# A change to a kernel

A Trainium2 kernel in raw Bass. Each change is traced through the code before it is run; then its result is given, and at the end why.

## The inputs

From the reference program:

~~~python
kernel_name = 'mk_perceiver_d1_seqx_r4_670a15'
~~~

The reference program's inputs, by name, type and shape:

~~~text
x: float32 [4, 256, 256]
ctx_1024: float32 [4, 4096, 256]
L0_xattn_w1_w: float32 [256, 256]
L0_xattn_w1_b: float32 [256]
L0_xattn_w2_w: float32 [256, 512]
L0_xattn_w2_b: float32 [256]
L0_attn_q_w: float32 [256, 256]
L0_attn_q_b: float32 [256]
L0_attn_k_w: float32 [256, 256]
L0_attn_k_b: float32 [256]
L0_attn_v_w: float32 [256, 256]
L0_attn_v_b: float32 [256]
L0_attn_o_w: float32 [256, 256]
L0_attn_o_b: float32 [256]
L0_ffn_gate_w: float32 [8, 256]
L0_ffn_wg: float32 [8, 1024, 256]
L0_ffn_wu: float32 [8, 1024, 256]
L0_ffn_wd: float32 [8, 256, 1024]
~~~

## The kernel

This version passes the check below. Parts that the changes do not touch are left out, as marked.

~~~python
import concourse.bass as bass
from concourse import mybir
from contextlib import ExitStack
F32 = mybir.dt.float32
F32R = mybir.dt.float32r
I32 = mybir.dt.int32
ALU = mybir.AluOpType
ACT = mybir.ActivationFunctionType
X_AXIS = mybir.AxisListType.X
P = 128
BATCH, NTOK, D = 4, 256, 256
KEYS = 4096
TOK = BATCH * NTOK
TILES = TOK // P
TPB = NTOK // P
DUOS = TILES // 2
DC = D // P
KT = KEYS // P
BANK = 512
TPG = BANK // P
CHUNKS = KEYS // BANK
PIECES = KEYS // BANK
PAIR = 2
PAIRS = KT // PAIR
HEADS, DH, WIN = 16, 16, 64
HPC = P // DH
SEEN = [P, P + WIN]
KEY0 = [0, P - WIN]
UNITS = [(t, hc) for t in range(2) for hc in range(DC)]
GROUPS = [HPC * (t + 1) // 4 for t, _ in UNITS]
GROUP0 = [sum(GROUPS[:u]) for u in range(len(UNITS))]
E, INNER, TOPK = 8, 1024, 2
IC = INNER // P
MAT = D * INNER // P
NMAT = 3
MATGROUPS = MAT // BANK
SLOT_TILES = (TOK * TOPK + E * (P - 1)) // P
SLOTS = SLOT_TILES * P
ROW = D + 2
RESULTS = TOK * TOPK
WARM = 8
EPS = 1e-5
LOWEST = -3.0e38
MASKED = -1.0e30
FIRST = 1
EPB = E // BATCH
PPB = EPB * NMAT
GPB = PPB * MATGROUPS
BESIDE = 2
WAITING = BESIDE * CHUNKS // MATGROUPS
GPB_ACT = GPB - MATGROUPS
def perceiver(nc, x, ctx, w1_w, w1_b, w2_w, w2_b, q_w, q_b, k_w, k_b, v_w, v_b, o_w, o_b,
              gate_w, wg, wu, wd, out):
    stack = ExitStack()
    with stack:
        def sb(name, cols, dt=F32):
            return stack.enter_context(nc.sbuf_tensor(name, [P, cols], dt))
        def sem(name):
            return stack.enter_context(nc.semaphore(name))
        wt_dram = nc.dram_tensor("turned_weights", [E, P, NMAT * MAT], F32).ap()
        xg_dram = nc.dram_tensor("rows_by_expert", [SLOTS, ROW], F32).ap()
        y_dram = nc.dram_tensor("results_by_token", [RESULTS + P, D], F32).ap()
# ... lines 63 to 65 left out
        def cut(region, widths):
            at, parts = 0, []
            for w in widths:
                parts.append(region[:, at:at + w])
                at += w
            assert at <= region.shape[1], (at, region.shape)
            return parts
# ... lines 73 to 82 left out
        qT, kT, x2nT = [r.rearrange("p (c n) -> p c n", c=DC) for r in (qT_f, kT_f, x2nT_f)]
        v_tok = v_f.rearrange("p (t d) -> p t d", t=TILES)
# ... lines 85 to 107 left out
        def two_parts(name, cols):
            return [stack.enter_context(nc.sbuf_tensor(f"{name}_{part}", [P, cols], F32R)) for part in ("high", "low")]
# ... lines 110 to 120 left out
        vwT = sb("vwT", DC * D)[:, :].rearrange("p (c n) -> p c n", c=DC)
# ... lines 122 to 128 left out
        earlier = sb("earlier", P)
# ... lines 130 to 134 left out
        vbr = sb("vb_rows", D)
# ... lines 136 to 169 left out
        before = sb("chosen_before", TILES * E)[:, :].rearrange("p (t e) -> p t e", t=TILES)
# ... lines 171 to 179 left out
        psum = stack.enter_context(nc.psum_tensor("psum", [P, 8 * BANK], F32))
        bank = [psum[:, n * BANK:(n + 1) * BANK] for n in range(8)]
# ... lines 182 to 190 left out
        dve_step = sem("dve_step")
        var_ready, sd_ready, xn_ready = sem("var_ready"), sem("sd_ready"), sem("xn_ready")
        setup_done, setup_act, setup_dve = sem("setup_done"), sem("setup_act"), sem("setup_dve")
# ... lines 194 to 201 left out
        w_turned, w_out, waiting_out = sem("w_turned"), sem("w_out"), sem("waiting_out")
        oT_ready = sem("oT_ready")
        fused_done, x1_ready = sem("fused_done"), sem("x1_ready")
        p2_done, proj_done, p2_act, p2_dve = sem("p2_done"), sem("proj_done"), sem("p2_act"), sem("p2_dve")
        zeroed = sem("zeroed")
        q_ready, v_ready = sem("q_ready"), sem("v_ready")
        local_done, row_max, bias_ready, local_exp = sem("local_done"), sem("row_max"), sem("bias_ready"), sem("local_exp")
# ... lines 209 to 245 left out
        N_CONST = 12
# ... lines 247 to 256 left out
            def load_ctx(b, n, quarters):
                src = ctx[bass.ds(b, 1)].rearrange("a (p t) d -> p (a t) d", p=P)
                for q in quarters:
                    t = slice(q * KT // 4, (q + 1) * KT // 4)
                    sp.dma_start(ctx_sb[n][:, t, :], src[:, t, :]).then_inc(ctx_loaded[n][q], 16)
            def load_piece(b, k):
                e = b * EPB + k // NMAT
                m = k % NMAT
                if m < 2:
                    src = (wg, wu)[m][bass.ds(e, 1)].rearrange("a (c p) n -> p (a c) n", p=P)
                    dst = w_nat[k % 2].rearrange("p (c n) -> p c n", c=IC)
                else:
                    src = wd[bass.ds(e, 1)].rearrange("a (c p) n -> p (a c) n", p=P)
                    dst = w_nat[k % 2].rearrange("p (c n) -> p c n", c=DC)
                sp.dma_start(dst, src).then_inc(w_loaded[k % 2], 16)
            def store_piece(b, k):
                e = b * EPB + k // NMAT
                m = k % NMAT
                if k == WAITING:
                    sp.wait_ge(waiting_out, b * MATGROUPS + MATGROUPS)
                else:
                    sp.wait_ge(w_out, b * GPB_ACT + (k + 1 - (k > WAITING)) * MATGROUPS + FIRST)
                sp.dma_start(wt_dram[bass.ds(e, 1), :, m * MAT:(m + 1) * MAT].rearrange("a p n -> p (a n)"),
                             w_turn[k % 2]).then_inc(w_stored[k % 2], 16)
# ... lines 281 to 305 left out
            def expert_rows(j):
                e = sp.value_load(owner[0:1, bass.ds(j, 1)], min_val=0, max_val=E - 1)
                return wt_dram[bass.ds(e, 1), :, :].rearrange("a p n -> p (a n)")
            def load_rows(j, n, waits):
                if waits:
                    sp.wait_ge(xgT_ready, j - 1)
                sp.dma_start(xg[n], xg_dram[bass.ds(j * P, P), :]).then_inc(xg_loaded[n], 16)
            def load_up(j, n, waits):
                rows = expert_rows(j)
                if waits:
                    sp.wait_ge(low_ready, (j - 1) * 4)
                sp.dma_start(w_up[n], rows[:, 0:2 * MAT]).then_inc(up_loaded[n], 16)
            def load_down(j, n, waits):
                rows = expert_rows(j)
                if waits:
                    sp.wait_ge(y_done, j - 1)
                sp.dma_start(w_down[n], rows[:, 2 * MAT:3 * MAT]).then_inc(down_loaded[n], 16)
# ... lines 323 to 356 left out
        def _(pool):
# ... lines 358 to 412 left out
            for n in range(2):
                pool.wait_ge(w_stored[n], 16 * E * NMAT // 2 + FIRST)
            nc.gpsimd.memset(v_own_f, 0.0).then_inc(zeroed, 1)
            for hc in range(DC):
                nc.gpsimd.memset(local[DC + hc][:, :, 0:KEY0[1]], 0.0).then_inc(zeroed, 1)
            pool.dma_start(xg_dram.rearrange("(t p) d -> p t d", p=P),
                           no_row[:, :].rearrange("p (a d) -> p a d", a=1).broadcast_to([P, SLOT_TILES, ROW])).then_inc(zero_stored, 16)
            pool.wait_ge(p2_act, 4 + DC)
            def local_queries(b, u):
                t, hc = UNITS[u]
                src = qT[:, hc, bass.ds(b * NTOK + t * P, P)].rearrange("p (a n) -> p a n", a=1).broadcast_to([P, HPC, P])
                own = head_rows[:, :].rearrange("p (h a) -> p h a", a=1).broadcast_to([P, HPC, P])
                nc.gpsimd.tensor_tensor(q_own[u % 2], src, own, ALU.mult).then_inc(q_ready, 1)
            def local_norm(b, u):
                t = UNITS[u][0]
                pool.wait_ge(inv_ready, b * len(UNITS) + u + 1)
                part = local[u][:, :, KEY0[t]:KEY0[t] + SEEN[t]]
                nc.gpsimd.tensor_tensor(part, part, hinv[:, u, :].rearrange("p (h a) -> p h a", a=1).broadcast_to([P, HPC, SEEN[t]]),
                                        ALU.mult).then_inc(normed, 1)
            def local_batch(b, more):
                for u in range(len(UNITS)):
                    if u < 3 or more:
                        local_norm(b if u < 3 else b + 1, (u + 1) % 4)
                    if u < 1 or more:
                        pool.wait_ge(local_done, b * len(UNITS) + u + 2 + FIRST)
                        local_queries(b if u < 1 else b + 1, (u + 3) % 4)
            local_queries(0, 0)
# ... lines 440 to 442 left out
            local_queries(0, 2)
            pool.wait_ge(p2_act, 4 + 3 * DC)
            with pool.Fori(0, BATCH - 1) as b:
                local_batch(b, True)
            local_batch(BATCH - 1, False)
            pool.wait_ge(localpv_done, BATCH * len(UNITS) + FIRST)
            for n in range(TOPK):
                nc.gpsimd.iota(rows[n][:, :, D + 1], pattern=[[P * TOPK, TILES]], base=n, channel_multiplier=TOPK,
# ... lines 451 to 460 left out
            def store_results(j, n, before):
                pool.wait_ge(y_ready, j + 1)
                if before is not None:
                    pool.wait_ge(y_stored[1 - n], before)
                if j is not 0:
                    pool.wait_ge(paused, j)
                nc.gpsimd.tensor_tensor(pool_pause[:, 0:1], zeros[:, 0:1], zeros[:, 0:1], ALU.add).then_inc(paused, 1)
                pool.indirect_dma_start(
                    out=y_dram, out_offset=bass.IndirectOffsetOnAxis(ap=target[n][:, :], axis=0),
                    in_=yt[n], in_offset=None).then_inc(y_stored[n], 16)
# ... lines 471 to 477 left out
        def _(act):
            def deviation(k, s):
                two = slice(2 * s, 2 * s + 2)
                act.wait_ge(var_ready, k * DUOS + s + 1)
                nc.scalar.activation(sd[:, two], mv[:, two, 1], ACT.Sqrt, bias=eps_c[:, :]).then_inc(sd_ready, 1)
            def turned_norm(k, dst, banks, done, at, out):
                deviation(k, 0)
                for s in range(DUOS):
                    if s + 1 < DUOS:
                        deviation(k, s + 1)
                    act.wait_ge(done, at + s)
                    copy(dst[:, :, 2 * s * P:(2 * s + 2) * P], bank[banks[s]].rearrange("p (c n) -> p c n", c=DC)).then_inc(out, 1)
            def copy(dst, src):
                return nc.scalar.activation(dst, src, ACT.Copy)
# ... lines 492 to 509 left out
            with act.Fori(0, BATCH // 2) as i:
                for n in range(2):
                    b = i * 2 + n
                    def expert_out(g):
                        k = g // MATGROUPS
                        if g % MATGROUPS == 0:
                            act.wait_ge(w_stored[k % 2], b * (16 * PPB // 2) + 16 * (k // 2) + FIRST)
                        act.wait_ge(w_turned, b * GPB + g + 1 + FIRST)
                        copy(w_turn[k % 2][:, (g % MATGROUPS) * BANK:(g % MATGROUPS + 1) * BANK], bank[4 + g % 2]).then_inc(w_out, 1)
                    def ctx_out(ch):
                        for c in range(DC):
                            act.wait_ge(ctx_turned, b * (CHUNKS * DC) + (ch * DC + c + 1))
                            if c == 0 and ch < 2:
                                act.wait_ge(pv_done, b * PAIRS + FIRST)
                            elif c == 0:
                                act.wait_ge(scores_done, b * (CHUNKS * TPB) + (ch - 1) * TPB + FIRST)
                            copy(ctxT_hi[:, ch % 2, c, :], bank[c]).then_inc(ctxT_high, 1)
                    def probs(k):
                        for t in range(TPB):
                            part = scores[t][:, k * (KEYS // PIECES):(k + 1) * (KEYS // PIECES)]
                            nc.scalar.activation(part, part, ACT.Exp, bias=nmax[:, t:t + 1],
                                                 accum_out=lpart[:, t, k:k + 1]).then_inc(exp_done, 1)
                    def values_high(g):
                        if g >= 4:
                            act.wait_ge(pv_done, b * PAIRS + g - 3 + FIRST)
                        copy(val_hi[:, g % 4], ctx_sb[n][:, g * PAIR:(g + 1) * PAIR, :]).then_inc(val_high[1], 1)
                    ctx_out(0)
                    for ch in range(CHUNKS):
                        if ch + 1 < CHUNKS:
                            ctx_out(ch + 1)
                        for g in range(BESIDE * ch, BESIDE * (ch + 1)):
                            expert_out(g)
                    act.wait_ge(max_ready, b * TPB + TPB)
                    act.wait_ge(x1_ready, b + FIRST)
                    probs(0)
                    values_high(1)
                    probs(1)
                    for g in range(PAIRS):
                        act.wait_ge(probs_turned, b * PAIRS + g + 1 + FIRST)
                        act.wait_ge(pv_done, b * PAIRS + max(g - 1, 0) + FIRST)
                        copy(pT_hi[:, g % 2], bank[g % 2].rearrange("p (k n) -> p k n", k=PAIR)).then_inc(probsT_high, 1)
                        if g % 2 == 0 and g // 2 + 2 < PIECES:
                            probs(g // 2 + 2)
                        elif g % 2 == 1 and g + 2 < PAIRS:
                            values_high(g + 2)
                    for g in range(BESIDE * CHUNKS + MATGROUPS, GPB):
                        expert_out(g)
            turned_norm(1, x2nT, range(DUOS), p2_done, 1, p2_act)
            act.wait_ge(biases_loaded, 16 * len(biases))
            for s in range(4 * DC):
                act.wait_ge(proj_done, s + 1)
                half, (dst, bias), c = s // (2 * DC), ((qT, qbc), (kT, kbc))[s // DC % 2], s % DC
                nc.scalar.activation(dst[:, c, half * BANK:(half + 1) * BANK], bank[(4 + s) % 8], ACT.Identity,
                                     bias=bias[:, c:c + 1]).then_inc(p2_act, 1)
            def local_softmax(b, u):
                t = UNITS[u][0]
                act.wait_ge(bias_ready, b * len(UNITS) + u + 1)
                for h in range(HPC):
                    part = local[u][:, h, KEY0[t]:KEY0[t] + SEEN[t]]
                    last = nc.scalar.activation(part, part, ACT.Exp, bias=hbias[:, u, h:h + 1], scale=float(DH) ** -0.5,
                                                accum_out=hsum[:, u, h:h + 1])
                last.then_inc(local_exp, 1)
            def local_batch(b, more):
                for u in range(len(UNITS)):
                    if u < 2 or more:
                        local_softmax(b if u < 2 else b + 1, (u + 2) % 4)
# ... lines 576 to 587 left out
            def group_of(n, g):
                return w_up[n].rearrange("p (m c n) -> p m c n", m=2, c=DC)[:, g // 2, :, g % 2 * BANK:(g % 2 + 1) * BANK]
            def high(n, g):
                copy(w_hi[:, g % 3], group_of(n, g)).then_inc(high_ready, 1)
            def tile_step(j, n, first=False, last=False):
# ... lines 593 to 601 left out
                if not last:
                    act.wait_ge(up_loaded[1 - n], (j + 1 + n) * 8 + 8 if n else (j + 2) * 8)
                    act.wait_ge(u_done, j * 2 + 2)
                    for g in range(3):
                        high(1 - n, g)
            def tile_hidT(j, n):
                for half in range(2):
                    act.wait_ge(hid_turned, j * 2 + half + 1)
                    copy(hidT[n][:, half * BANK:(half + 1) * BANK], bank[4 + half]).then_inc(hidT_ready, 1)
# ... lines 611 to 621 left out
        def _(dve):
            step = [0]
            def then(ins):
                step[0] += 1
                ins.then_inc(dve_step, 1)
                dve.wait_ge(dve_step, step[0])
            def statistics(k, s):
                two = range(2 * s, 2 * s + 2)
                for t in two:
                    last = nc.vector.bn_stats(bn[:, t, :], xr[:, t, :])
                then(last)
                for t in two:
                    last = nc.vector.bn_aggr(mv[:, t, :], bn[:, t, :])
                last.then_inc(var_ready, 1)
            def normalise(k, s, dst):
                two = slice(2 * s, 2 * s + 2)
                dve.wait_ge(sd_ready, k * DUOS + s + 1)
                then(nc.vector.reciprocal(rstd[:, two], sd[:, two]))
                for t in range(2 * s, 2 * s + 2):
                    nc.vector.tensor_scalar(dst[:, t, :], xr[:, t, :], mv[:, t, 0:1], rstd[:, t:t + 1],
                                            ALU.subtract, ALU.mult).then_inc(xn_ready, 1)
            def layer_norm(k, dst, before):
                for s in range(DUOS):
                    before(s)
                    statistics(k, s)
                    if s > 0:
                        normalise(k, s - 1, dst)
                normalise(k, DUOS - 1, dst)
            layer_norm(0, xn, lambda s: dve.wait_ge(x_loaded[s], 16))
            for s in range(4):
# ... lines 652 to 656 left out
                nc.vector.tensor_tensor(part, part, b2r[:, :].rearrange("p (a d) -> p a d", a=1).broadcast_to([P, 2, D]),
                                        ALU.add).then_inc(setup_dve, 1)
            step_at = step[0]
            PER = 2
            with dve.Fori(0, BATCH // 2) as i:
                for n in range(2):
                    b = i * 2 + n
                    def then_b(ins, k):
                        ins.then_inc(dve_step, 1)
                        dve.wait_ge(dve_step, b * PER + (step_at + k))
                    def ctx_low(ch):
                        for c in range(DC):
                            dve.wait_ge(ctxT_high, b * (CHUNKS * DC) + (ch * DC + c + 1))
                            nc.vector.tensor_tensor(ctxT_lo[:, ch % 2, c, :], bank[c], ctxT_hi[:, ch % 2, c, :].bitcast(F32),
                                                    ALU.subtract).then_inc(ctxT_ready, 1)
# ... lines 672 to 688 left out
                    def waiting_piece(g):
                        if g == 0:
                            dve.wait_ge(w_stored[WAITING % 2], b * (16 * PPB // 2) + 16 * (WAITING // 2) + FIRST)
                        at = WAITING * MATGROUPS + g
                        dve.wait_ge(w_turned, b * GPB + at + 1 + FIRST)
                        nc.vector.tensor_copy(w_turn[WAITING % 2][:, g * BANK:(g + 1) * BANK], bank[4 + at % 2]).then_inc(waiting_out, 1)
                    def values_low(g):
                        dve.wait_ge(val_high[g % 2], b * (PAIRS // 2) + g // 2 + 1)
                        nc.vector.tensor_tensor(val_lo[:, g % 4], ctx_sb[n][:, g * PAIR:(g + 1) * PAIR, :], val_hi[:, g % 4].bitcast(F32),
                                                ALU.subtract).then_inc(val_ready, 1)
                    def probs_low(g):
                        dve.wait_ge(probsT_high, b * PAIRS + g + 1)
                        nc.vector.tensor_tensor(pT_lo[:, g % 2], bank[g % 2].rearrange("p (k n) -> p k n", k=PAIR), pT_hi[:, g % 2].bitcast(F32),
                                                ALU.subtract).then_inc(probsT_ready, 1)
# ... lines 703 to 712 left out
                    dve.wait_ge(exp_done, b * (TPB * PIECES) + TPB * PIECES)
                    then_b(nc.vector.tensor_reduce(lsum[:, :], lpart, axis=X_AXIS, op=ALU.add), 1)
                    then_b(nc.vector.reciprocal(linv[:, :], lsum[:, :]), 2)
                    dve.wait_ge(pv_done, b * PAIRS + PAIRS + FIRST)
# ... lines 717 to 720 left out
                    for t in range(TPB):
                        part = xr[:, bass.ds(b * TPB + t, 1), :].rearrange("p a d -> p (a d)")
                        last = nc.vector.scalar_tensor_tensor(out=part, in0=bank[6][:, t * D:(t + 1) * D], scalar=linv[:, t:t + 1], in1=part,
                                                              op0=ALU.mult, op1=ALU.add)
                    last.then_inc(x1_ready, 1)
            step[0] += BATCH * PER
            dve.wait_ge(x1_ready, BATCH + FIRST)
            dve.wait_ge(probs_turned, BATCH * PAIRS + FIRST)
            layer_norm(1, x2n, lambda s: None)
            dve.wait_ge(xn_ready, 2 * TILES)
            dve.wait_ge(biases_loaded, 16 * len(biases))
            then(nc.vector.tensor_tensor(xr, xr, obr[:, :].rearrange("p (a d) -> p a d", a=1).broadcast_to([P, TILES, D]), ALU.add))
            for s in range(4):
                dve.wait_ge(proj_done, 4 * DC + s + 1)
                nc.vector.tensor_tensor(v_tok[:, 2 * s:2 * s + 2, :], bank[(4 + 4 * DC + s) % 8].rearrange("p (t d) -> p t d", t=2),
                                        vbr[:, :].rearrange("p (a d) -> p a d", a=1).broadcast_to([P, 2, D]),
                                        ALU.add).then_inc(p2_dve, 1)
            dve.wait_ge(p2_dve, 4)
            dve.wait_ge(zeroed, 1 + DC)
            def local_values(b):
                dve.wait_ge(localpv_done, b * len(UNITS) + FIRST)
                for t in range(TPB):
                    dst = v_own[:, t].rearrange("p c (h n) -> p (c h) n", h=HPC)[:, :, 0:DH]
                    last = nc.vector.tensor_copy(dst, v_tok[:, bass.ds(b * TPB + t, 1), :].rearrange("p a (h n) -> p (a h) n", n=DH))
                last.then_inc(v_ready, 1)
            def local_max(b, u):
                t = UNITS[u][0]
                dve.wait_ge(local_done, b * len(UNITS) + u + 1 + FIRST)
                wide = P if t == 0 else NTOK
                nc.vector.memset(pause[:, 0:1], 0.0)
                for h in range(HPC):
                    at = (u * HPC * P if t == 0 else 0) + h * wide
                    last = nc.vector.tensor_tensor_reduce(
                        out=local[u][:, h, KEY0[t]:KEY0[t] + SEEN[t]], in0=psum[:, at:at + SEEN[t]], in1=mask[t][:, :],
                        scale=1.0, scalar=LOWEST, op0=ALU.add, op1=ALU.max, accum_out=hmax[:, u, h:h + 1])
                last.then_inc(row_max, 1)
                dve.wait_ge(row_max, b * len(UNITS) + u + 1 + FIRST)
                nc.vector.tensor_scalar(hbias[:, u, :], hmax[:, u, :], -float(DH) ** -0.5, None, ALU.mult).then_inc(bias_ready, 1)
            def local_inv(b, u):
                dve.wait_ge(local_exp, b * len(UNITS) + u + 1)
                nc.vector.reciprocal(hinv[:, u, :], hsum[:, u, :]).then_inc(inv_ready, 1)
            def local_evict(b, u, groups):
                for g in groups:
                    at = GROUP0[u] + g
                    dve.wait_ge(local_turned, b * sum(GROUPS) + at + 1 + FIRST)
                    nc.vector.tensor_copy(pT[:, at % 4], bank[4 + at % 2].rearrange("p (k n) -> p k n", k=TPG)).then_inc(localT_ready, 1)
            def local_out(b, u):
                t, hc = UNITS[u]
                dve.wait_ge(localpv_done, b * len(UNITS) + u + 1 + FIRST)
                nc.vector.tensor_copy(headsT[:, hc, bass.ds(b * NTOK + t * P, P)], bank[6 + u % 2][:, 0:P]).then_inc(heads_ready, 1)
            def local_batch(b, more):
                for u in range(len(UNITS)):
                    local_evict(b, u, range(2))
                    if u < 3 or more:
                        local_inv(b if u < 3 else b + 1, (u + 1) % 4)
                    if u < 2 or more:
                        local_max(b if u < 2 else b + 1, (u + 2) % 4)
                    local_evict(b, u, range(2, GROUPS[u]))
                    local_out(b, u)
                if more:
                    local_values(b + 1)
            local_values(0)
            local_max(0, 0)
            local_max(0, 1)
            local_inv(0, 0)
            with dve.Fori(0, BATCH - 1) as b:
                local_batch(b, True)
            local_batch(BATCH - 1, False)
            def output(s):
                dve.wait_ge(p2c_done, s + 1)
                part = xr[:, 2 * s:2 * s + 2, :]
                then(nc.vector.tensor_tensor(part, part, bank[s].rearrange("p (t d) -> p t d", t=2), ALU.add))
            layer_norm(2, x3n, output)
            dve.wait_ge(p3_done, 5)
            then(nc.vector.tensor_copy(lo, bank[4][:, 0:TILES * E].rearrange("p (t e) -> p t e", t=TILES)))
            def over_e(col):
                return col.rearrange("p (t a) -> p t a", a=1).broadcast_to([P, TILES, E])
            then(nc.vector.tensor_reduce(lmax[:, :], lo, axis=X_AXIS, op=ALU.max))
            nc.vector.tensor_tensor(ex, lo, over_e(lmax[:, :]), ALU.subtract).then_inc(lm_ready, 1)
            other = lo.rearrange("p t (a f) -> p t a f", a=1).broadcast_to([P, TILES, E, E])
            own = lo.rearrange("p t (e a) -> p t e a", a=1).broadcast_to([P, TILES, E, E])
            nc.vector.tensor_tensor(above, other, own, ALU.is_gt)
            then(nc.vector.tensor_tensor(ties, other, own, ALU.is_equal))
            flat = "p t e f -> p t (e f)"
            low = lower_i.rearrange("p e f -> p (e f)").rearrange("p (a n) -> p a n", a=1).broadcast_to([P, TILES, E * E])
            then(nc.vector.tensor_tensor(ties.rearrange(flat), ties.rearrange(flat), low, ALU.mult))
            then(nc.vector.tensor_tensor(above.rearrange(flat), above.rearrange(flat), ties.rearrange(flat), ALU.add))
            then(nc.vector.tensor_reduce(place, above, axis=X_AXIS, op=ALU.add))
            nc.vector.tensor_scalar(chosen, place, float(TOPK) - 0.5, None, ALU.is_lt).then_inc(chosen_ready, 1)
# ... lines 810 to 813 left out
            nc.vector.tensor_reduce(before, above, axis=X_AXIS, op=ALU.add)
            nc.vector.tensor_reduce(csum[:, :], chosen.rearrange("p t e -> p e t"), axis=X_AXIS, op=ALU.add).then_inc(sums_ready, 1)
            for n in range(TOPK):
                nc.vector.tensor_scalar(nth[n], place, float(n), None, ALU.is_equal)
# ... lines 818 to 846 left out
            def tile_xgT(j, n):
                dve.wait_ge(xg_turned, j + 1)
                nc.vector.tensor_copy(way[n][:, :], xg[n][:, D:ROW])
                nc.vector.tensor_copy(xgT_hi[:, n], bank[7][:, 0:DC * P]).then_inc(xgT_high, 1)
                dve.wait_ge(xgT_high, j + 1)
                nc.vector.tensor_tensor(xgT_lo[:, n], bank[7][:, 0:DC * P], xgT_hi[:, n].bitcast(F32), ALU.subtract).then_inc(xgT_ready, 1)
            def low(n, g, count):
                dve.wait_ge(high_ready, count)
                whole = w_up[n].rearrange("p (m c n) -> p m c n", m=2, c=DC)[:, g // 2, :, g % 2 * BANK:(g % 2 + 1) * BANK]
                nc.vector.tensor_tensor(w_lo[:, g % 3], whole, w_hi[:, g % 3].bitcast(F32), ALU.subtract).then_inc(low_ready, 1)
            def tile_hid(j, n):
                for half in range(2):
                    dve.wait_ge(silu_ready, j * 2 + half + 1)
                    dve.wait_ge(u_done, j * 2 + half + 1)
                    cols = slice(half * BANK, (half + 1) * BANK)
                    last = nc.vector.tensor_tensor(hid[n][:, cols], silu[n][:, cols], bank[2 + half], ALU.mult)
                last.then_inc(hid_ready, 1)
            def tile_way(j, n, again):
                if again is not None:
                    dve.wait_ge(y_stored[n], again)
                nc.vector.tensor_copy(weight[n][:, :], way[n][:, 0:1])
                return nc.vector.tensor_copy(target[n][:, :], way[n][:, 1:2])
            def tile_y(j, n):
                dve.wait_ge(y_done, j + 1)
                nc.vector.tensor_scalar(yt[n], bank[6][:, 0:D], weight[n][:, 0:1], None, ALU.mult).then_inc(y_ready, 1)
            def tile_step(j, n, fresh=False, last=False):
                if j is not 0:
                    tile_way(j - 1, 1 - n, None if fresh else (j - 2 + n) * 8)
                low(n, 3, j * 4 + 4)
                tile_hid(j, n)
                if not last:
                    tile_xgT(j + 1, 1 - n)
                    for g in range(3):
                        low(1 - n, g, (j + 1) * 4 + g + 1)
                if j is not 0:
                    tile_y(j - 1, 1 - n)
# ... lines 883 to 894 left out
            for t in range(TILES):
                dve.wait_ge(y_loaded[t], 16)
                then(nc.vector.tensor_tensor(x3n[:, t, :], y_of[:, t, 0, :], y_of[:, t, 1, :], ALU.add))
                nc.vector.tensor_tensor(x3n[:, t, :], x3n[:, t, :], xr[:, t, :], ALU.add).then_inc(out_ready, 1)
        @block.tensor
        def _(pe):
            def turn(dst, src):
                return nc.tensor.transpose(dst, src, ident[0:src.shape[0], 0:src.shape[0]])
            def turn_two(k, s, src, dst):
                pe.wait_ge(xn_ready, k * TILES + 2 * s + 2)
                for c in range(DC):
                    for t in range(2):
                        last = turn(dst[:, (c * 2 + t) * P:(c * 2 + t + 1) * P], src[:, 2 * s + t, c * P:(c + 1) * P])
                return last
# ... lines 909 to 912 left out
            def turn_weight(nat, width, f0, s):
                w = nat.rearrange("p (c n) -> p c n", c=DC)
                for f in range(2):
                    for o in range(DC):
                        last = turn(bank[s][:, (f * DC + o) * P:(f * DC + o + 1) * P], w[:, o, (f0 + f) * P:(f0 + f + 1) * P])
                return last
# ... lines 919 to 924 left out
            for s in range(4):
                kc, half = s // 2, s % 2
                for c in range(DC):
                    last = nc.tensor.matmul(bank[(2, 7, 0, 1)[s]], w1T[:, c, kc * P:(kc + 1) * P], xnT[:, c, half * BANK:(half + 1) * BANK],
                                            start=c == 0, stop=c == DC - 1)
                last.then_inc(setup_done, 1)
            for s in range(4):
                for t in range(2):
                    for c in range(DC):
                        last = nc.tensor.matmul(bank[3 + s][:, t * D:(t + 1) * D], xnT[:, c, (2 * s + t) * P:(2 * s + t + 1) * P],
                                                w2T[:, c, :], start=c == 0, stop=c == DC - 1)
                last.then_inc(setup_done, 1)
            pe.wait_ge(small_loaded, 16 * 4)
            pe.wait_ge(setup_act, 9)
            for s, nat in enumerate((q_nat, k_nat, v_nat, o_nat)):
                if s >= 2:
                    pe.wait_ge(setup_dve, s - 1)
                turn_weight(nat, D, 0, (2, 7, 3, 4)[s]).then_inc(setup_done, 1)
            pe.wait_ge(setup_act, 15)
            with pe.Fori(0, BATCH // 2) as i:
                for n in range(2):
                    b = i * 2 + n
                    def turn_ctx(ch):
                        if ch % 2 == 0:
                            pe.wait_ge(ctx_loaded[n][ch // 2], i * 16 + 16)
                        for c in range(DC):
                            if ch == 0:
                                pe.wait_ge(probsT_ready, b * PAIRS + FIRST)
                            else:
                                pe.wait_ge(ctxT_ready, b * (CHUNKS * DC) + (ch - 1) * DC + c + 1)
                            for k in range(TPG):
                                last = turn(bank[c][:, k * P:(k + 1) * P], ctx_sb[n][:, ch * TPG + k, c * P:(c + 1) * P])
                            last.then_inc(ctx_turned, 1)
                    def score(ch):
                        if ch == 0:
                            pe.wait_ge(queries_ready, b + 1)
                        pe.wait_ge(ctxT_ready, b * (CHUNKS * DC) + (ch + 1) * DC)
                        for t in range(TPB):
                            pe.wait_ge(scores_out, b * (TPB * CHUNKS) + max(ch - 1, 0) * TPB + (t + 1 if ch else 0) + FIRST)
                            for c in range(DC):
                                for m, (q, k) in enumerate(((bf_lo, ctxT_hi), (bf_hi, ctxT_lo), (bf_hi, ctxT_hi))):
                                    last = nc.tensor.matmul(bank[2 + t], q[:, n, c, t * P:(t + 1) * P], k[:, ch % 2, c, :],
                                                            start=c == 0 and m == 0, stop=c == DC - 1 and m == 2)
                            last.then_inc(scores_done, 1)
                    def turn_expert(g):
                        k, gq = g // MATGROUPS, g % MATGROUPS
                        if gq == 0:
                            pe.wait_ge(w_loaded[k % 2], b * (16 * PPB // 2) + 16 * (k // 2 + 1))
                        if 0 <= g - 2 - WAITING * MATGROUPS < MATGROUPS:
                            pe.wait_ge(waiting_out, b * MATGROUPS + g - 1 - WAITING * MATGROUPS)
                        else:
                            pe.wait_ge(w_out, b * GPB_ACT + max(g - 1 - (MATGROUPS if g > WAITING * MATGROUPS + 2 else 0), 0) + FIRST)
                        for q in range(TPG):
                            if k % NMAT < 2:
                                src = w_nat[k % 2].rearrange("p (c n) -> p c n", c=IC)[:, TPG * (gq % 2) + q, (gq // 2) * P:(gq // 2 + 1) * P]
                            else:
                                ic = 2 * gq + q // 2
                                src = w_nat[k % 2].rearrange("p (c n) -> p c n", c=DC)[:, q % 2, ic * P:(ic + 1) * P]
                            last = turn(bank[4 + g % 2][:, q * P:(q + 1) * P], src)
                        last.then_inc(w_turned, 1)
                    turn_ctx(0)
                    for ch in range(CHUNKS):
                        if ch + 1 < CHUNKS:
                            turn_ctx(ch + 1)
                        score(ch)
                        for g in range(BESIDE * ch, BESIDE * (ch + 1)):
                            turn_expert(g)
                    for g in range(WAITING * MATGROUPS, (WAITING + 1) * MATGROUPS):
                        turn_expert(g)
                    def turn_probs(g):
                        if g % 2 == 0:
                            pe.wait_ge(exp_done, b * (TPB * PIECES) + (g // 2 + 1) * TPB)
                        if g < 2:
                            pe.wait_ge(ctxT_ready, b * (CHUNKS * DC) + CHUNKS * DC)
                        else:
                            pe.wait_ge(probsT_ready, b * PAIRS + g - 1 + FIRST)
                        for k in range(PAIR):
                            for t in range(TPB):
                                at = k * NTOK + t * P
                                last = turn(bank[g % 2][:, at:at + P], scores[t][:, (g * PAIR + k) * P:(g * PAIR + k + 1) * P])
                        last.then_inc(probs_turned, 1)
                    def weigh(g):
                        pe.wait_ge(val_ready, b * PAIRS + g + 1)
                        pe.wait_ge(probsT_ready, b * PAIRS + g + 1 + FIRST)
                        if g == 0:
                            pe.wait_ge(x1_ready, b + FIRST)
                        for k in range(PAIR):
                            for c in range(DC):
                                for m, (v, p) in enumerate(((val_lo, pT_hi), (val_hi, pT_lo), (val_hi, pT_hi))):
                                    last = nc.tensor.matmul(bank[6 + c][:, 0:NTOK], v[:, g % 4, k, c * P:(c + 1) * P], p[:, g % 2, k, :],
                                                            start=g == 0 and k == 0 and m == 0,
                                                            stop=g == PAIRS - 1 and k == PAIR - 1 and m == 2)
                        last.then_inc(pv_done, 1)
# ... lines 1018 to 1025 left out
                    for t in range(TPB):
                        for c in range(DC):
                            last = nc.tensor.matmul(bank[6][:, t * D:(t + 1) * D], oT[:, c, t * P:(t + 1) * P], w2T[:, DC + c, :],
                                                    start=c == 0, stop=c == DC - 1)
                    last.then_inc(fused_done, 1)
            pe.wait_ge(x1_ready, BATCH + FIRST)
            pe.wait_ge(w_out, BATCH * GPB_ACT + FIRST)
            def project(s):
                half, w, hc = s // (2 * DC), (qwT, kwT)[s // DC % 2], s % DC
                if s >= 4:
                    pe.wait_ge(p2_act, s - 3)
                for c in range(DC):
                    last = nc.tensor.matmul(bank[(4 + s) % 8], w[:, c, hc * P:(hc + 1) * P], x2nT[:, c, half * BANK:(half + 1) * BANK],
                                            start=c == 0, stop=c == DC - 1)
                last.then_inc(proj_done, 1)
            for s in range(DUOS):
                turn_two(1, s, x2n, bank[s]).then_inc(p2_done, 1)
                if s >= 1:
                    pe.wait_ge(p2_act, 2)
                    project(s - 1)
            pe.wait_ge(p2_act, 4)
            for s in range(DUOS - 1, 4 * DC):
                project(s)
            for s in range(4):
                at = 4 + 4 * DC + s
                pe.wait_ge(p2_act, at - 7)
                for t in range(2):
                    for c in range(DC):
                        last = nc.tensor.matmul(bank[at % 8][:, t * D:(t + 1) * D], x2nT[:, c, (2 * s + t) * P:(2 * s + t + 1) * P],
                                                vwT[:, c, :], start=c == 0, stop=c == DC - 1)
                last.then_inc(proj_done, 1)
            pe.wait_ge(p2_act, 4 + 4 * DC)
            pe.wait_ge(p2_dve, 4)
            pe.wait_ge(zeroed, 1 + DC)
            def local_score(b, u):
                t, hc = UNITS[u]
                pe.wait_ge(q_ready, b * len(UNITS) + u + 1)
                pe.wait_ge(row_max, b * len(UNITS) + u + FIRST)
                for h in range(HPC):
                    at = u * HPC * P + h * P if t == 0 else h * NTOK
                    last = nc.tensor.matmul(psum[:, at:at + SEEN[t]], q_own[u % 2][:, h, :],
                                            kT[:, hc, bass.ds(b * NTOK + KEY0[t], SEEN[t])], start=True, stop=True)
                last.then_inc(local_done, 1)
            def local_turn(b, u, g):
                tiles = UNITS[u][0] + 1
                at = GROUP0[u] + g
                pe.wait_ge(localT_ready, b * sum(GROUPS) + max(at - 1, 0) + FIRST)
                for k in range(TPG):
                    h, kt = (g * TPG + k) // tiles, k % tiles
                    last = turn(bank[4 + at % 2][:, k * P:(k + 1) * P], local[u][:, h, kt * P:(kt + 1) * P])
                last.then_inc(local_turned, 1)
            def local_weigh(b, u):
                t, hc = UNITS[u]
                tiles = t + 1
                if u == 0:
                    pe.wait_ge(v_ready, b + 1)
                pe.wait_ge(heads_ready, b * len(UNITS) + max(u - 1, 0) + FIRST)
                for g in range(GROUPS[u]):
                    pe.wait_ge(localT_ready, b * sum(GROUPS) + GROUP0[u] + g + 1 + FIRST)
                    for k in range(TPG):
                        h, kt = (g * TPG + k) // tiles, k % tiles
                        last = nc.tensor.matmul(bank[6 + u % 2][:, 0:P], v_own[:, kt, hc, h * P:(h + 1) * P], pT[:, (GROUP0[u] + g) % 4, k, :],
                                                start=g == 0 and k == 0, stop=g == GROUPS[u] - 1 and k == TPG - 1)
                    if g + 2 < GROUPS[u]:
                        local_turn(b, u, g + 2)
                last.then_inc(localpv_done, 1)
            def local_batch(b, more):
                for u in range(len(UNITS)):
                    pe.wait_ge(normed, b * len(UNITS) + u + 1)
                    local_turn(b, u, 0)
                    local_turn(b, u, 1)
                    if u < 2 or more:
                        local_score(b if u < 2 else b + 1, (u + 2) % 4)
                    local_weigh(b, u)
            local_score(0, 0)
            local_score(0, 1)
            with pe.Fori(0, BATCH - 1) as b:
                local_batch(b, True)
            local_batch(BATCH - 1, False)
            pe.wait_ge(heads_ready, BATCH * len(UNITS) + FIRST)
            for s in range(4):
                for t in range(2):
                    for c in range(DC):
                        last = nc.tensor.matmul(bank[s][:, t * D:(t + 1) * D], headsT[:, c, (2 * s + t) * P:(2 * s + t + 1) * P],
                                                owT[:, c, :], start=c == 0, stop=c == DC - 1)
                last.then_inc(p2c_done, 1)
            def logits(s):
                pe.wait_ge(p3_act, s + 1)
                for t in range(2 * s, 2 * s + 2):
                    for c in range(DC):
                        last = nc.tensor.matmul(bank[4][:, t * E:(t + 1) * E], x3nT[:, c, t * P:(t + 1) * P], gwT[:, c, :],
                                                start=c == 0, stop=c == DC - 1)
                return last
# ... lines 1119 to 1126 left out
            pe.wait_ge(sums_ready, 1)
            nc.tensor.matmul(bank[6][:, 0:E], ones[:, :], csum[:, :], start=True, stop=True).then_inc(counts_done, 1)
            nc.tensor.matmul(bank[5][:, 0:TILES * E], ones[:, :], before.rearrange("p t e -> p (t e)"), start=False, stop=True).then_inc(ranks_done, 1)
            pe.wait_ge(slots_ready, 1)
            def tile_turn(j, n, arrived):
                pe.wait_ge(xg_loaded[n], arrived)
                if j is not 0:
                    pe.wait_ge(xgT_ready, j)
                for c in range(DC):
                    last = turn(bank[7][:, c * P:(c + 1) * P], xg[n][:, c * P:(c + 1) * P])
                last.then_inc(xg_turned, 1)
            def turn_hid(j, n):
                pe.wait_ge(hid_ready, j + 1)
                if j is not 0:
                    pe.wait_ge(hidT_ready, j * 2)
                for half in range(2):
                    for k in range(TPG):
                        at = (half * TPG + k) * P
                        last = turn(bank[4 + half][:, k * P:(k + 1) * P], hid[n][:, at:at + P])
                    last.then_inc(hid_turned, 1)
# ... lines 1147 to 1164 left out
            def tile_down(j, n, arrived):
                pe.wait_ge(down_loaded[n], arrived)
                if j is not 0:
                    pe.wait_ge(y_ready, j)
                for ic in range(IC):
                    if ic % TPG == 0:
                        pe.wait_ge(hidT_ready, j * 2 + ic // TPG + 1)
                    at = ic * D
                    last = nc.tensor.matmul(bank[6][:, 0:D], hidT[n][:, ic * P:(ic + 1) * P], w_down[n][:, at:at + D],
                                            start=ic == 0, stop=ic == IC - 1)
                last.then_inc(y_done, 1)
# ... lines 1176 to 1181 left out
            def two_tiles(j2, more):
                tile_up(j2, 1)
                tile_turn(j2 + 1, 0, (j2 + 3) * 8)
                tile_down(j2 - 1, 0, (j2 + 1) * 8)
                tile_up(j2 + 1, 0)
                if more:
                    tile_turn(j2 + 2, 1, (j2 + 3) * 8)
                tile_down(j2, 1, (j2 + 1) * 8)
# ... lines 1190 to 1194 left out
_INS = ["x", "ctx_1024", "L0_xattn_w1_w", "L0_xattn_w1_b", "L0_xattn_w2_w", "L0_xattn_w2_b", "L0_attn_q_w", "L0_attn_q_b",
        "L0_attn_k_w", "L0_attn_k_b", "L0_attn_v_w", "L0_attn_v_b", "L0_attn_o_w", "L0_attn_o_b", "L0_ffn_gate_w",
        "L0_ffn_wg", "L0_ffn_wu", "L0_ffn_wd"]
def kernel(**inputs):
# ... lines 1199 to 1203 left out
    for name in _INS:
        a = np.ascontiguousarray(inputs[name])
        arrays[name + "_dram"] = a
        args.append(nc.dram_tensor(name + "_dram", a.shape, mybir.dt.from_np(a.dtype), kind="ExternalInput").ap())
    out = nc.dram_tensor("out_dram", (BATCH, NTOK, D), F32, kind="ExternalOutput").ap()
# ... lines 1209 to 1212 left out
~~~

## The check

Each version is built for the chip and then run in the instruction-level simulator with its race detector on. The run must end, and the outputs must be finite and agree with the reference within bounds. A version can fail by a data race, a semaphore race, a deadlock, NaN or inf, wrong values, a read of memory that it has not written, or a refusal by the build. The simulator fills memory that was never written with NaN and refuses most reads of bytes that still belong to an earlier tile. The race detector takes semaphore waits and drains, with what follows from them, as order. Queue order serves between TensorE's matmuls and transposes, except in the row-tile case below; on another engine it does not order a compute instruction's write after an earlier compute instruction's read, whatever the distance. It also counts as data races, when nothing orders them, two engines on one PSUM bank and 32-partition quadrant, reads included; two matmuls from different row tiles of one tiling mode into one bank and quadrant; and two Pool instructions in which different Q7 cores both read or both write the same 16 partitions, the cores being counted from each operand's start partition. A wait on an engine's compute instruction covers its earlier compute instructions. Most reads of SBUF or PSUM bytes last written under another tensor's name are refused, padding included.

## Change 1, to the kernel above

~~~diff
--- before.py
+++ after.py
@@ -535,10 +535,10 @@
                         copy(val_hi[:, g % 4], ctx_sb[n][:, g * PAIR:(g + 1) * PAIR, :]).then_inc(val_high[1], 1)
                     ctx_out(0)
                     for ch in range(CHUNKS):
+                        for g in range(BESIDE * ch, BESIDE * (ch + 1)):
+                            expert_out(g)
                         if ch + 1 < CHUNKS:
                             ctx_out(ch + 1)
-                        for g in range(BESIDE * ch, BESIDE * (ch + 1)):
-                            expert_out(g)
                     act.wait_ge(max_ready, b * TPB + TPB)
                     act.wait_ge(x1_ready, b + FIRST)
                     probs(0)
@@ -730,13 +730,6 @@
             dve.wait_ge(xn_ready, 2 * TILES)
             dve.wait_ge(biases_loaded, 16 * len(biases))
             then(nc.vector.tensor_tensor(xr, xr, obr[:, :].rearrange("p (a d) -> p a d", a=1).broadcast_to([P, TILES, D]), ALU.add))
-            for s in range(4):
-                dve.wait_ge(proj_done, 4 * DC + s + 1)
-                nc.vector.tensor_tensor(v_tok[:, 2 * s:2 * s + 2, :], bank[(4 + 4 * DC + s) % 8].rearrange("p (t d) -> p t d", t=2),
-                                        vbr[:, :].rearrange("p (a d) -> p a d", a=1).broadcast_to([P, 2, D]),
-                                        ALU.add).then_inc(p2_dve, 1)
-            dve.wait_ge(p2_dve, 4)
-            dve.wait_ge(zeroed, 1 + DC)
             def local_values(b):
                 dve.wait_ge(localpv_done, b * len(UNITS) + FIRST)
                 for t in range(TPB):
@@ -779,10 +772,17 @@
                     local_out(b, u)
                 if more:
                     local_values(b + 1)
-            local_values(0)
             local_max(0, 0)
             local_max(0, 1)
             local_inv(0, 0)
+            for s in range(4):
+                dve.wait_ge(proj_done, 4 * DC + s + 1)
+                nc.vector.tensor_tensor(v_tok[:, 2 * s:2 * s + 2, :], bank[(4 + 4 * DC + s) % 8].rearrange("p (t d) -> p t d", t=2),
+                                        vbr[:, :].rearrange("p (a d) -> p a d", a=1).broadcast_to([P, 2, D]),
+                                        ALU.add).then_inc(p2_dve, 1)
+            dve.wait_ge(p2_dve, 4)
+            dve.wait_ge(zeroed, 1 + DC)
+            local_values(0)
             with dve.Fori(0, BATCH - 1) as b:
                 local_batch(b, True)
             local_batch(BATCH - 1, False)
@@ -984,11 +984,11 @@
                         last.then_inc(w_turned, 1)
                     turn_ctx(0)
                     for ch in range(CHUNKS):
+                        for g in range(BESIDE * ch, BESIDE * (ch + 1)):
+                            turn_expert(g)
                         if ch + 1 < CHUNKS:
                             turn_ctx(ch + 1)
                         score(ch)
-                        for g in range(BESIDE * ch, BESIDE * (ch + 1)):
-                            turn_expert(g)
                     for g in range(WAITING * MATGROUPS, (WAITING + 1) * MATGROUPS):
                         turn_expert(g)
                     def turn_probs(g):
@@ -1046,21 +1046,11 @@
             pe.wait_ge(p2_act, 4)
             for s in range(DUOS - 1, 4 * DC):
                 project(s)
-            for s in range(4):
-                at = 4 + 4 * DC + s
-                pe.wait_ge(p2_act, at - 7)
-                for t in range(2):
-                    for c in range(DC):
-                        last = nc.tensor.matmul(bank[at % 8][:, t * D:(t + 1) * D], x2nT[:, c, (2 * s + t) * P:(2 * s + t + 1) * P],
-                                                vwT[:, c, :], start=c == 0, stop=c == DC - 1)
-                last.then_inc(proj_done, 1)
             pe.wait_ge(p2_act, 4 + 4 * DC)
-            pe.wait_ge(p2_dve, 4)
-            pe.wait_ge(zeroed, 1 + DC)
             def local_score(b, u):
                 t, hc = UNITS[u]
                 pe.wait_ge(q_ready, b * len(UNITS) + u + 1)
-                pe.wait_ge(row_max, b * len(UNITS) + u + FIRST)
+                pe.wait_ge(row_max, b * len(UNITS) + (0 if u == 1 else u) + FIRST)
                 for h in range(HPC):
                     at = u * HPC * P + h * P if t == 0 else h * NTOK
                     last = nc.tensor.matmul(psum[:, at:at + SEEN[t]], q_own[u % 2][:, h, :],
@@ -1099,6 +1089,16 @@
                     local_weigh(b, u)
             local_score(0, 0)
             local_score(0, 1)
+            for s in range(4):
+                at = 4 + 4 * DC + s
+                pe.wait_ge(p2_act, at - 7)
+                for t in range(2):
+                    for c in range(DC):
+                        last = nc.tensor.matmul(bank[at % 8][:, t * D:(t + 1) * D], x2nT[:, c, (2 * s + t) * P:(2 * s + t + 1) * P],
+                                                vwT[:, c, :], start=c == 0, stop=c == DC - 1)
+                last.then_inc(proj_done, 1)
+            pe.wait_ge(p2_dve, 4)
+            pe.wait_ge(zeroed, 1 + DC)
             with pe.Fori(0, BATCH - 1) as b:
                 local_batch(b, True)
             local_batch(BATCH - 1, False)
~~~

### Trace

1. The hunks in order.
- ACT context loop: `expert_out(2ch, 2ch+1)` now precedes `ctx_out(ch+1)`; banks 4/5 and banks 0/1, `w_out`, `ctxT_high`.
- DVE: the four `v_tok` adds and the `p2_dve`, `zeroed` waits leave their place.
- DVE: they return after `local_inv(0, 0)`, with `local_values(0)` behind them.
- PE context loop: `turn_expert(2ch, 2ch+1)` precedes `turn_ctx(ch+1)` and `score(ch)`; banks 4/5, 0/1, 2/3.
- PE: the value projection (banks 4 to 7) and its two waits leave.
- PE: `local_score` for u=1 waits for `row_max` of 0 instead of 1, plus base and FIRST.
- PE: the value projection returns after `local_score(0, 1)`.

2. Constants: MAT=2048, MATGROUPS=4, GPB=24, GPB_ACT=20, WAITING=4, so g=0..15 run beside chunks 0..7.

3. Does the new ACT/PE order form a cycle? At ch=0 PE issues `turn_ctx(0)`, experts 0 and 1, `turn_ctx(1)`, `score(0)`; ACT issues `ctx_out(0)`, experts 0 and 1, `ctx_out(1)`. At ch=4 expert 8 needs expert 6 out, and `ctx_out(5)` needs scores of chunks 0..3, which PE issued in earlier trips. At ch=7 expert 15 waits for `w_out` b*20+15, already served in ACT order. The printed waits have no cycle; the SP interleaving is left out.

4. Does u=1 overwrite live scores? Units 0 and 1 use columns 0..1023 (banks 0, 1) and 1024..2047 (banks 2, 3). For batch 0, `pe.wait_ge(p2_act, 4 + 4 * DC)` covers the projection evictions from banks 0 to 3. For b=1, u=1 waits for 4+0+1=5, all four maxima of batch 0, including units 2 and 3 that span banks 0 to 3. DVE reading banks 0/1 while PE writes 2/3 is disjoint. `q_own[1]` has its own `q_ready` wait.

5. Is the moved value projection safe? Banks (12+s)%8 are 4..7; `p2_act` 5..8 covers their evictions. DVE needs only `local_done` and ACT's `local_exp` before reaching the adds, neither of which needs `v_tok`. PE then waits for `p2_dve` 4 before `local_turn` writes banks 4/5. `local_max` for u=0 and 1 writes `local[0]` and `local[1]`, while Pool's `zeroed` memsets write `local[2]` and `local[3]`; the wait still precedes the batch loop. This part closes.

6. Back to the context loop, first trip, b=0. What touched banks 4 and 5 last? In setup, PE writes `bank[3 + s][:, t * D:(t + 1) * D]`, s=0..3, hence banks 3, 4, 5, 6. DVE's setup loop ends each s with `.then_inc(setup_dve, 1)`; its bank-reading lines are among those left out. PE's `if s >= 2: pe.wait_ge(setup_dve, s - 1)` waits for 1 before reusing bank 3 and for 2 before bank 4, which fits DVE evicting bank 3+s in trip s. Bank 5 then belongs to `setup_dve` 3, and PE never waits for 3 in the printed lines.

7. What ordered bank 5 before the change? `score(0)` and `turn_ctx(1)` wait for `ctxT_ready` with no FIRST; DVE increments it in `ctx_low`, after its setup loop. Such a wait covers DVE's earlier reads, and it stood ahead of `turn_expert(1)`.

8. What stands ahead now? `setup_act` 15 is ACT's count. `turn_ctx(0)` waits for `ctx_loaded` and `probsT_ready >= 0 + FIRST`. `turn_expert(0)` waits for `w_loaded[0]` and `w_out >= FIRST`; `turn_expert(1)` for `w_out >= FIRST` again. The FIRST values stand for a state before any real result; DVE's printed setup shows no such increment after trip 3. None of these visibly implies that DVE's trip s=2 is over. `turn_expert(1)` writes `bank[5]` with transposes.

9. Is bank 4 covered for `turn_expert(0)`? The `setup_dve` 2 wait covers DVE's read, and `setup_act` 15 plausibly covers the eviction of the turned `o_nat`. Bank 6 is first reused by `weigh`, behind `val_ready` from DVE. Only bank 5 is exposed.

10. Weighing: the Trainium skill's PSUM page says that TensorE writing while VectorE accesses the same bank and quadrant collides, without arbitration. The first-trip write of bank 5 lost its only visible ordering after DVE's setup read. Left-out ACT or semaphore priming lines could restore it indirectly, but nothing printed suggests so. The moved projection and the `row_max` relaxation hold. The forecast is a data race on PSUM bank 5 in the first batch.

Verdict before the run: it fails with a data race (chance of passing: 17 in 100).

### Result

The version failed with a data race.

~~~text
PsumBankConflict: PSUM bank conflict (core 0): PE WRITE(psum) and the earlier DVE READ(psum) both use PSUM bank 5, partitions 0-31, and nothing orders them: the earlier instruction is DVE instruction #33 and engine PE is only synchronized with DVE instructions through #32.
Prior Instruction I-1718 : DVE TensorTensor wait:S[setup_done]>=14 out=[dt.float32@residual_set+1024:[[2048, 128], [1, 512]]] in=[dt.float32@residual_set+1024:[[2048, 128], [1, 512]], dt.float32@psum_set+2560:[[4096, 128], [1, 512]]] op=AluOpType.add  update:S[dve_step]++1
Current Instruction I-3071 :  PE Matmult wait:S[w_out]>=R[PE_tmp_3063] out=[dt.float32@psum_set+2560:[[4096, 128], [1, 128]]] in=[dt.float32@ident_set:[[128, 128], [1, 128]], dt.float32@region_w_set+1024:[[8192, 128], [1, 128]]] start_tensor_calc=True stop_tensor_calc=True is_transpose=True tile_size=(128, 128) tile_position=(0, 0) 
~~~

## Trying a fix

Step 10, from steps 6 to 8, found it: DVE #33 reads bank 5 at residual offset 1024, trip `s=2`; PE has #32, fitting `setup_dve` 2. I-3071 is `turn_expert(1)`. PE must wait for `setup_dve` 3; once, before the loop, suffices. Bank 6 stays behind `val_ready`.

~~~diff
--- before.py
+++ after.py
@@ -942,4 +942,5 @@
                 turn_weight(nat, D, 0, (2, 7, 3, 4)[s]).then_inc(setup_done, 1)
             pe.wait_ge(setup_act, 15)
+            pe.wait_ge(setup_dve, 3)
             with pe.Fori(0, BATCH // 2) as i:
                 for n in range(2):
~~~

The third `setup_dve` increment follows DVE #33, so the wait orders the bank 5 read before `turn_expert(1)`. The printed setup matmuls are issued before the wait and the loop gives four increments, so no cycle is visible; the fourth is ordered after the counted three. Remaining risk lies in left-out SP order for the moved expert work and in the later projection and `row_max` moves, which look covered. A pass is likely. Chance of passing: 86 in 100.

The patched version passed the check.

The run confirms that waiting for a third `setup_dve` count supplies the order that the message reports missing, with the change kept whole; the patched version was not run on a chip. That trip `s=2` makes this count after reading bank 5 was inferred partly from left-out lines. The patch cures the fault, but gives up any overlap of `turn_ctx(0)` and `turn_expert(0)` with that trip. No hunk was tested alone.

## Why change 1 failed

The deciding rule is that two engines on one PSUM bank and quadrant need an order; it is in the check and in the Trainium skill's PSUM page. Before the change, the `ctxT_ready` waits in `turn_ctx(1)` and `score(0)` gave it. By that page a TensorE write overlapping a VectorE read raises `PSUM_COLLISION` and may return wrong data, so on a chip the result could be wrong if the two accesses overlap in time; that was not run.

The trace in hindsight. The trace's forecast was right, by the real cause; steps 6 to 8 decided it. Step 6 inferred DVE's bank reads, and steps 8 and 10 the absence of other ordering, from left-out lines; the message confirms both for bank 5. Step 9's bank 4 claim rested partly on "plausibly"; the synchronization that the message reports bears on DVE's read of bank 4 only, and the pass of the patched version supports the rest. That pass also supports, under the simulator, the moved projection, the `row_max` change and the absence of a cycle in step 3.

To carry over. When work on a PSUM bank moves earlier past other waits, check whether those waits were the only order against another engine's earlier reads or writes in that bank and quadrant, down to the exact semaphore count still awaited.
